# Reworking the high/low split of x: x_hi by a rounding copy from x_sb, a check of its low bits, and a new Pool schedule for the split

A Trainium2 kernel in raw Bass, reviewed for correctness before it was run.

## The reference

~~~python
import numpy as np
import jax
import jax.numpy as jnp
def _softmax(x, axis=-1):
    return jax.nn.softmax(x, axis=axis)
def _gelu(x):
    return jax.nn.gelu(x, approximate=True)
def _silu(x):
    return jax.nn.silu(x)
def _sigmoid(x):
    return jax.nn.sigmoid(x)
def _layernorm(x, axis=-1, eps=1e-05):
    m = jnp.mean(x, axis=axis, keepdims=True)
    v = jnp.var(x, axis=axis, keepdims=True)
    return (x - m) / jnp.sqrt(v + eps)
def _scatter_add(tgt, idx, src, axis=0):
    return tgt.at[idx].add(src)
def _segment_sum(src, seg, n):
    return jax.ops.segment_sum(src, seg, n)
kernel_name = 'mk_adj_resnorm_d1_adj_r2_f619af'
def setup_inputs(seed: int=0):
    np.random.seed(seed)
    _w = jnp.asarray
    def _rec_inputs():
        import jax
        import jax.numpy as jnp
        _gk = jax.random.key(seed)
        x = -0.0002928 + 1 * jax.random.normal(jax.random.fold_in(_gk, 1), (8, 1024, 128), jnp.float32)
        _w = (1.0 + jnp.arange(1024, dtype=jnp.float32)) ** (-0.5)
        _w = _w / _w.mean()
        _pij = jnp.clip(0.015625 * _w[:, None] * _w[None, :], 0.0, 1.0)
        _a = jax.random.uniform(jax.random.fold_in(_gk, 2), (8, 1024, 1024)) < _pij
        adj = _a.astype(jnp.int32)
        return (x, adj)
    x, adj = _rec_inputs()
    def _L0_gnn_setup():
        import jax, jax.numpy as jnp
        import numpy as np
        B, N, D_IN, D_OUT, R = (8, 1024, 128, 128, 4)
        key = jax.random.key(seed)
        k1, k2, k3, k4 = jax.random.split(key, 4)
        x = jax.random.normal(k1, (B, N, D_IN), dtype=jnp.float32)
        adj = jnp.zeros((1,), dtype=jnp.float32)
        relation = jax.random.randint(k2, (B, N, N), 0, R + 1, dtype=jnp.int32)
        weight = jax.random.normal(k3, (R, D_IN, D_OUT), dtype=jnp.float32) * 0.05
        bias = jax.random.normal(k4, (D_OUT,), dtype=jnp.float32) * 0.05
        return {'x': x, 'adj': adj, 'relation': relation, 'weight': weight, 'bias': bias}
    _L0_gnn_all = _L0_gnn_setup()
    _L0_gnn_in = {k: v for k, v in _L0_gnn_all.items() if k in ('adj', 'weight', 'bias')}
    del _L0_gnn_all
    return {'x': x, 'adj': adj, 'L0_gnn_adj': _L0_gnn_in['adj'], 'L0_gnn_weight': _L0_gnn_in['weight'], 'L0_gnn_bias': _L0_gnn_in['bias']}
def reference(x, adj, L0_gnn_adj, L0_gnn_weight, L0_gnn_bias):
    import jax
    import jax.numpy as jnp
    def _L0_gnn_ref(x, adj, relation, weight, bias):
        import jax, jax.numpy as jnp
        import numpy as np
        B, N, D_IN, D_OUT, R = (8, 1024, 128, 128, 4)
        rel_ids = jnp.arange(1, weight.shape[0] + 1, dtype=relation.dtype)
        masks = (relation[None] == rel_ids[:, None, None, None]).astype(x.dtype)
        h = jnp.einsum('rbnm,bmd->rbnd', masks, x)
        y = jnp.einsum('rbnd,rdo->bno', h, weight)
        return y + bias
    x = _layernorm(x + _L0_gnn_ref(x, L0_gnn_adj, adj, L0_gnn_weight, L0_gnn_bias), axis=-1)
    return x
_drawn_inputs = setup_inputs
def setup_inputs(seed=0):
    import zlib
    import numpy as np
    out = dict(_drawn_inputs(seed))
    spreads = {}
    factors = {}
    for name, (base, spread) in spreads.items():
        noise = np.random.default_rng([zlib.crc32(name.encode()), seed]).standard_normal(out[name].shape)
        drawn = base * np.exp(spread * noise) if base else spread * noise
        out[name] = jnp.asarray(drawn.astype(out[name].dtype))
    for name, factor in factors.items():
        out[name] = (out[name] * factor).astype(out[name].dtype)
    return out
~~~

## The kernel before

This version passed the check below.

~~~python
import concourse.bass as bass
from concourse import mybir
from contextlib import ExitStack
WORD = 4
CH = 4
SET = 60.0
CAP = 2.0
FULL = 2048.5
TOP_BITS = 0xFFFFF000
def relational_layer(nc, x, adj, weight, bias, out):
    fp32, fp32r, bf16 = mybir.dt.float32, mybir.dt.float32r, mybir.dt.bfloat16
    code = mybir.dt.float8e5
    i32, u32, u8 = mybir.dt.int32, mybir.dt.uint32, mybir.dt.uint8
    ALU, ACT, AX = mybir.AluOpType, mybir.ActivationFunctionType, mybir.AxisListType
    B, N, D = x.shape
    R = weight.shape[0]
    P = 128
    TILES = N // P
    J = N // (WORD * P)
    O = TILES // CH
    OP = O * P
    HT = 2 * O
    UNITS = CH * B
    HALVES = 2 * B
    NADJ = 8
    NX = 4
    NMASK = 4
    NMT = 4
    NTOTAL = 3
    NBANK = 3
    NTP = 3
    NY = 2
    BANK = 512
    EPS = 1e-5
    LAST = B - 1
    PARTS = (0, 32, 64)
    x_p = x.rearrange("b (p t) d -> b p (t d)", p=P)
    out_p = out.rearrange("b (p t) d -> b p (t d)", p=P)
    adj_p = adj.rearrange("b (p c o) m -> b c p (o m)", p=P, c=CH)
    ctx = ExitStack()
    with ctx:
        def sb(name, shape, dt):
            return ctx.enter_context(nc.sbuf_tensor(name, shape, dt))
        def pb(name, shape, dt):
            return ctx.enter_context(nc.psum_tensor(name, shape, dt))
        def sem(name):
            return ctx.enter_context(nc.semaphore(name))
        adj_sb = sb("adj_sb", [P, NADJ, O * N], i32)
        mask = sb("mask", [P, NMASK, O * N], u8)
        maskT = sb("maskT", [P, NMT, J, WORD, OP], fp32r)
        counts = sb("counts", [P, UNITS], fp32)
        x_sb = sb("x_sb", [P, NX, TILES, D], fp32)
        x_top = sb("x_top", [P, TILES, D], u32)
        x_hi = sb("x_hi", [P, 2, TILES, D], fp32r)
        x_lo = sb("x_lo", [P, 2, TILES, D], fp32r)
        h_sb = sb("h_sb", [P, 2, HT, P], fp32)
        w_sb = sb("w_sb", [P, R, D], fp32)
        bias_rows = sb("bias_rows", [P, D], fp32)
        bias_rest = sb("bias_rest", [P, D], fp32)
        bias_fine = sb("bias_fine", [P, D], fp32)
        bias_parts = sb("bias_parts", [P, D], bf16)
        spread = sb("spread", [P, P], bf16)
        identity = sb("identity", [P, P], fp32)
        ones = sb("ones", [P, P], fp32)
        power = sb("power", [P, TILES], fp32)
        eps = sb("eps", [P, TILES], fp32)
        total = sb("total", [P, NTOTAL, TILES, D], fp32)
        stats = sb("stats", [P, 2, TILES, 6], fp32)
        mean_var = sb("mean_var", [P, 2, TILES, 2], fp32)
        var_eps = sb("var_eps", [P, 2, TILES], fp32)
        minus_mean = sb("minus_mean", [P, 2, TILES], fp32)
        scale = sb("scale", [P, 2, TILES], fp32)
        shift = sb("shift", [P, 2, TILES], fp32)
        out_sb = sb("out_sb", [P, B, TILES, D], fp32)
        above = sb("above", [P, 2], fp32)
        warm = sb("warm", [P, BANK], bf16)
        scratch = sb("scratch", [P, R * CH + 2], fp32)
        act_scratch = sb("act_scratch", [P, R * CH + 1], fp32)
        flag = sb("flag", [1, 1], i32)
        h_all = adj_sb[:, CH:CH + 2].rearrange("d n w -> d (n w)").bitcast(fp32).rearrange(
            "d (r t p) -> d r t p", r=R, t=TILES)
        h_ps = pb("h_ps", [P, NBANK, BANK], fp32)
        y_ps = pb("y_ps", [P, NY, HT, D], fp32)
        tp_ps = pb("tp_ps", [P, NTP, BANK], fp32)
        weights_loaded = sem("weights_loaded")
        bias_cleared = sem("bias_cleared")
        bias_loaded = sem("bias_loaded")
        bias_split = sem("bias_split")
        const_set = sem("const_set")
        warm_set = sem("warm_set")
        scratch_set = sem("scratch_set")
        x_loaded = [sem(f"x_loaded{s}") for s in range(NX)]
        adj_loaded = [sem(f"adj_loaded{s}") for s in range(NADJ)]
        masked = sem("masked")
        turned = sem("turned")
        expanded = sem("expanded")
        topped = sem("topped")
        hi_made = sem("hi_made")
        lo_made = sem("lo_made")
        multiplied = sem("multiplied")
        h_copied = sem("h_copied")
        projected = sem("projected")
        added = sem("added")
        measured = sem("measured")
        aggregated = sem("aggregated")
        var_ready = sem("var_ready")
        negated = sem("negated")
        scaled = sem("scaled")
        shifted = sem("shifted")
        normed = sem("normed")
        act_normed = sem("act_normed")
        stored = sem("stored")
        flag_step = sem("flag_step")
        flag_counted = sem("flag_counted")
        flag_ready = sem("flag_ready")
        g_loaded = sem("g_loaded")
        g_topped = sem("g_topped")
        g_split = sem("g_split")
        g_masked = sem("g_masked")
        g_turned = sem("g_turned")
        g_expanded = sem("g_expanded")
        g_multiplied = sem("g_multiplied")
        g_h_copied = sem("g_h_copied")
        g_projected = sem("g_projected")
        g_added = sem("g_added")
        g_measured = sem("g_measured")
        g_aggregated = sem("g_aggregated")
        g_var_ready = sem("g_var_ready")
        g_scaled = sem("g_scaled")
        g_normed = sem("g_normed")
        g_stored = sem("g_stored")
        ALL = slice(0, TILES)
        HALF = [slice(0, HT), slice(HT, TILES)]
        QUARTER = [slice(c * O, (c + 1) * O) for c in range(CH)]
        def flat(tiles):
            return tiles.rearrange("p t d -> p (t d)")
        def upper(values):
            return values.bitcast(bf16).rearrange("p (d two) -> p two d", two=2)[:, 1, :]
        def load_adj(eng, b, ch, slot, done):
            eng.dma_start(adj_sb[:, slot], adj_p[b, ch]).then_inc(done, 16)
        def load_x(eng, b, slot, done):
            eng.dma_start(flat(x_sb[:, slot]), x_p[b]).then_inc(done, 16)
        def store(eng, b, place, tiles, done):
            eng.dma_start(out_p[b][:, tiles.start * D:tiles.stop * D], flat(out_sb[:, place, tiles])).then_inc(done, 16)
        def take_top(x_slot, done):
            nc.vector.tensor_scalar(flat(x_top[:, :]), flat(x_sb[:, x_slot]).bitcast(u32), TOP_BITS, None,
                                    ALU.bitwise_and).then_inc(done, 1)
        def take_lo(eng, x_slot, slot, done):
            eng.tensor_tensor(flat(x_lo[:, slot]), flat(x_sb[:, x_slot]), flat(x_top[:, :]).bitcast(fp32),
                              ALU.subtract).then_inc(done, 1)
        def turn_words(of, bank, done):
            words = of.bitcast(fp32).rearrange("p (o k j) -> p o j k", o=O, j=J)
            for j in range(J):
                for o in range(O):
                    place = (j * O + o) * P
                    last = nc.tensor.transpose(tp_ps[:, bank, place:place + P], words[:, o, j], identity[:, :])
            last.then_inc(done, 1)
        def turned_codes(bank):
            return tp_ps[:, bank].bitcast(code).rearrange("k (j q e) -> k j e q", j=J, e=WORD)
        def part_products(part, slot, places, bank, first, last_part):
            n = (places.stop - places.start) * OP
            for t in range(TILES):
                last = nc.tensor.matmul(h_ps[:, bank, 0:n], (x_hi, x_lo)[part][:, slot, t, :],
                                        maskT[:, places, t // WORD, t % WORD, :],
                                        start=(first and t == 0), stop=(last_part and t == TILES - 1))
            return last
        def spread_bias(y, tiles):
            n = tiles.stop - tiles.start
            nc.tensor.matmul(y[:, 0:n, :], spread[:, :], bias_parts[:, :].unsqueeze(1).to_broadcast([P, n, D]),
                             start=True, stop=False)
        def project(h_of, y, relations, tiles, done, by):
            for n, s in enumerate(range(tiles.start, tiles.stop)):
                for r in range(relations):
                    last = nc.tensor.matmul(y[:, n, :], h_of(r)[:, s], w_sb[:, r, :], start=False,
                                            stop=(r == relations - 1 and s == tiles.stop - 1))
            last.then_inc(done, by)
        def measure_rows(slot, place, tiles, done, by):
            for s in range(tiles.start, tiles.stop):
                last = nc.vector.bn_stats(stats[:, slot, s, :], total[:, place, s, :])
            last.then_inc(done, by)
        def aggregate_rows(slot, tiles, done, by):
            for s in range(tiles.start, tiles.stop):
                last = nc.vector.bn_aggr(mean_var[:, slot, s, :], stats[:, slot, s, :])
            last.then_inc(done, by)
        def lift_variance(slot, tiles, done, by):
            n = tiles.stop - tiles.start
            nc.vector.tensor_tensor(var_eps[:, slot, tiles], mean_var[:, slot, tiles, 1], eps[:, 0:n], ALU.add).then_inc(done, by)
        def row_scales(slot, tiles, done, by):
            nc.gpsimd.tensor_tensor(scale[:, slot, tiles], var_eps[:, slot, tiles], power[:, tiles], ALU.pow).then_inc(done, by)
        def normalize(b, slot, place, tiles, done, by):
            for s in tiles:
                last = nc.vector.scalar_tensor_tensor(out_sb[:, b, s, :], total[:, place, s, :], mean_var[:, slot, s, 0:1],
                                                      scale[:, slot, s:s + 1].to_broadcast([P, D]), ALU.subtract, ALU.mult)
            last.then_inc(done, by)
        block = ctx.enter_context(nc.Block())
        @block.sync
        def _(sp):
            def load_unit(u):
                if u >= NADJ:
                    sp.wait_ge(masked, u - NADJ + 1)
                load_adj(sp, u // CH, u % CH, u % NADJ, adj_loaded[u % NADJ])
            def load_batch(b):
                if b >= NX:
                    sp.wait_ge(added, CH * (b - NX + 1))
                load_x(sp, b, b % NX, x_loaded[b % NX])
            load_unit(0)
            load_batch(0)
            for u in range(1, UNITS):
                load_unit(u)
                if u % CH == (2 if u >= CH else 3) and u // CH + 1 < B:
                    load_batch(u // CH + 1)
            for b in range(LAST):
                sp.wait_ge(normed, CH * (b + 1))
                sp.wait_ge(act_normed, CH * (b + 1))
                store(sp, b, b, ALL, stored)
            sp.wait_ge(normed, CH * LAST + 2)
            sp.wait_ge(act_normed, CH * LAST + 2)
            store(sp, LAST, LAST, HALF[0], stored)
            for c in range(2):
                sp.wait_ge(normed, CH * LAST + 3 + c)
                sp.wait_ge(act_normed, CH * LAST + 3)
                store(sp, LAST, LAST, QUARTER[2 + c], stored)
            sp.wait_ge(flag_ready, 1)
            again = sp.value_load(flag[0:1, 0:1], min_val=0, max_val=P)
            sp.wait_ge(stored, 16 * (LAST + 3))
            with sp.If(again > 0):
                sp.dma_start(w_sb[:, 1:R, :], weight[1:R].rearrange("r d o -> d r o")).then_inc(weights_loaded, 16)
                sp.sem_inc(g_stored, 16)
                with sp.Fori(0, B) as b:
                    sp.wait_ge(g_stored, 16 * (b + 1))
                    load_x(sp, b, 0, g_loaded)
                    for ch in range(CH):
                        load_adj(sp, b, ch, ch, g_loaded)
                    sp.wait_ge(g_normed, b + 1)
                    store(sp, b, 0, ALL, g_stored)
                sp.wait_ge(g_stored, 16 * (B + 1))
            sp.end_ifs()
        @block.gpsimd
        def _(pool):
            nc.gpsimd.memset(warm[:, :], 0.0).then_inc(warm_set, 1)
            nc.gpsimd.memset(bias_rows[:, :], 0.0).then_inc(bias_cleared, 1)
            nc.gpsimd.memset(ones[:, :], 1.0).then_inc(const_set, 1)
            pool.wait_ge(const_set, 1)
            nc.gpsimd.affine_select(identity[:, :], ones[:, :], [[-1, P]], ALU.is_equal, 0.0, base=0,
                                    channel_multiplier=1).then_inc(const_set, 1)
            nc.gpsimd.memset(power[:, :], -0.5).then_inc(const_set, 1)
            nc.gpsimd.memset(eps[:, :], EPS).then_inc(const_set, 1)
            nc.gpsimd.memset(spread[:, :], 1.0).then_inc(const_set, 1)
            nc.gpsimd.memset(bias_parts[:, :], 0.0).then_inc(bias_split, 1)
            def split_bias():
                pool.wait_ge(bias_loaded, 16 * len(PARTS))
                nc.gpsimd.tensor_tensor(bias_rest[:, :], bias_rows[:, :], upper(bias_rows[:, :]),
                                        ALU.subtract).then_inc(bias_split, 1)
                pool.wait_ge(bias_split, 2)
                nc.gpsimd.tensor_tensor(bias_fine[:, :], bias_rest[:, :], upper(bias_rest[:, :]),
                                        ALU.subtract).then_inc(bias_split, 1)
            def hi(b):
                pool.wait_ge(topped, b + 1)
                if b >= 2:
                    pool.wait_ge(multiplied, CH * (b - 1))
                nc.gpsimd.tensor_copy(flat(x_hi[:, b % 2]), flat(x_top[:, :]).bitcast(fp32)).then_inc(hi_made, 1)
            def lo(b):
                take_lo(nc.gpsimd, b % NX, b % 2, lo_made)
            def scales(b, tiles, count, by):
                pool.wait_ge(var_ready, count)
                if b >= 2:
                    pool.wait_ge(normed, CH * (b - 1))
                    pool.wait_ge(act_normed, CH * (b - 1))
                nc.gpsimd.tensor_scalar(minus_mean[:, b % 2, tiles], mean_var[:, b % 2, tiles, 0], -1.0, 0.0,
                                        ALU.mult, ALU.add).then_inc(negated, by)
                row_scales(b % 2, tiles, scaled, by)
                pool.wait_ge(scaled, count)
                pool.wait_ge(negated, count)
                nc.gpsimd.tensor_tensor(shift[:, b % 2, tiles], minus_mean[:, b % 2, tiles], scale[:, b % 2, tiles],
                                        ALU.mult).then_inc(shifted, by)
            def scales_half(hf):
                scales(hf // 2, HALF[hf % 2], 2 * (hf + 1), 2)
            hi(0)
            split_bias()
            for b in range(B):
                if b + 1 < B:
                    hi(b + 1)
                if b >= 1:
                    scales_half(2 * b - 1)
                if b + 1 < B:
                    lo(b + 1)
                scales_half(2 * b)
            scales(LAST, QUARTER[2], 2 * (HALVES - 1) + 1, 1)
            pool.wait_ge(var_ready, 2 * HALVES)
            row_scales(LAST % 2, QUARTER[3], scaled, 1)
            pool.wait_ge(flag_ready, 1)
            again = pool.value_load(flag[0:1, 0:1], min_val=0, max_val=P)
            with pool.If(again > 0):
                with pool.Fori(0, B) as b:
                    pool.wait_ge(g_topped, b + 1)
                    take_lo(nc.gpsimd, 0, 0, g_split)
                    nc.gpsimd.tensor_copy(flat(x_hi[:, 0]), flat(x_top[:, :]).bitcast(fp32)).then_inc(g_split, 1)
                    pool.wait_ge(g_var_ready, b + 1)
                    row_scales(0, ALL, g_scaled, 1)
            pool.end_ifs()
        @block.scalar
        def _(act):
            def expand(u):
                act.wait_ge(turned, u + 1)
                if u >= NMT:
                    act.wait_ge(multiplied, u - NMT + 1)
                nc.scalar.activation(maskT[:, u % NMT], turned_codes(u % NTP), ACT.Copy,
                                     accum_out=counts[:, u:u + 1]).then_inc(expanded, 1)
            def copy_half(hf):
                act.wait_ge(multiplied, 2 * (hf + 1))
                if hf >= 2:
                    act.wait_ge(projected, 2 * (hf - 1))
                nc.scalar.activation(h_sb[:, hf % 2].rearrange("d t p -> d (t p)"), h_ps[:, hf % NBANK],
                                     ACT.Copy).then_inc(h_copied, 2)
            def copy_quarter(hf, c):
                act.wait_ge(multiplied, 2 * hf + c + 1)
                if hf >= 2:
                    act.wait_ge(projected, 2 * (hf - 1))
                nc.scalar.activation(h_sb[:, hf % 2, QUARTER[c]].rearrange("d t p -> d (t p)"),
                                     h_ps[:, (hf + c) % NBANK, 0:OP], ACT.Copy).then_inc(h_copied, 1)
            def finish(b, tiles, count, by):
                act.wait_ge(shifted, count)
                for s in tiles:
                    last = nc.scalar.activation(out_sb[:, b, s, :], total[:, b % NTOTAL, s, :], ACT.Identity,
                                                bias=shift[:, b % 2, s:s + 1], scale=scale[:, b % 2, s:s + 1])
                last.then_inc(act_normed, by)
            def finish_half(hf):
                finish(hf // 2, range(HT * (hf % 2) + 1, HT * (hf % 2) + HT, O), 2 * (hf + 1), 2)
            act.wait_ge(bias_cleared, 1)
            for q in PARTS:
                act.dma_start(bias_rows[q:q + 1, :], bias.unsqueeze(0)).then_inc(bias_loaded, 16)
            act.dma_start(w_sb[:, 0, :], weight[0]).then_inc(weights_loaded, 16)
            expand(0)
            expand(1)
            copy_quarter(0, 0)
            expand(2)
            copy_quarter(0, 1)
            expand(3)
            expand(4)
            copy_half(1)
            expand(5)
            for hf in range(2, HALVES - 1):
                if hf > 2:
                    copy_half(hf - 1)
                expand(2 * hf + 2)
                expand(2 * hf + 3)
                if hf >= 3:
                    finish_half(hf - 3)
            copy_half(HALVES - 2)
            finish_half(HALVES - 4)
            copy_quarter(HALVES - 1, 0)
            finish_half(HALVES - 3)
            copy_quarter(HALVES - 1, 1)
            finish_half(HALVES - 2)
            finish(LAST, (HT + 1,), 2 * (HALVES - 1) + 1, 1)
            act.wait_ge(scratch_set, 1)
            act.wait_ge(flag_ready, 1)
            again = act.value_load(flag[0:1, 0:1], min_val=0, max_val=P)
            with act.If(again > 0):
                with act.Fori(0, B) as b:
                    for r in range(R):
                        for half in range(2):
                            for ch in (2 * half, 2 * half + 1):
                                k = CH * R * b + CH * r + ch
                                act.wait_ge(g_turned, k + 1)
                                if r > 0:
                                    act.wait_ge(g_multiplied, 2 * R * b + 2 * r + half - 1)
                                nc.scalar.copy(act_scratch[:, CH * r + ch + 1:CH * r + ch + 2], act_scratch[:, 0:1])
                                nc.scalar.activation(maskT[:, ch], turned_codes(ch % NTP), ACT.Copy).then_inc(g_expanded, 1)
                            act.wait_ge(g_multiplied, 2 * R * b + 2 * r + half + 1)
                            nc.scalar.copy(h_all[:, r, HALF[half]].rearrange("d t p -> d (t p)"),
                                           h_ps[:, half]).then_inc(g_h_copied, 1)
            act.end_ifs()
        @block.vector
        def _(dve):
            nc.vector.memset(act_scratch[:, :], 0.0).then_inc(scratch_set, 1)
            def convert(u):
                dve.wait_ge(adj_loaded[u % NADJ], 16 * (u // NADJ + 1))
                if u >= NMASK:
                    dve.wait_ge(turned, u - NMASK + 1)
                nc.vector.tensor_scalar(mask[:, u % NMASK], adj_sb[:, u % NADJ].bitcast(u32), CAP, SET,
                                        ALU.min, ALU.mult).then_inc(masked, 1)
            def top(b):
                dve.wait_ge(x_loaded[b % NX], 16 * (b // NX + 1))
                if b >= 1:
                    dve.wait_ge(hi_made, b)
                    dve.wait_ge(lo_made, b)
                take_top(b % NX, topped)
            def add(b, y, tiles, count, by):
                dve.wait_ge(projected, count)
                if b >= NTOTAL:
                    dve.wait_ge(act_normed, CH * (b - NTOTAL + 1))
                nc.vector.tensor_tensor(total[:, b % NTOTAL, tiles], y, x_sb[:, b % NX, tiles], ALU.add).then_inc(added, by)
            def measure(b, tiles, count, by):
                dve.wait_ge(added, count)
                measure_rows(b % 2, b % NTOTAL, tiles, measured, by)
            def variances(b, tiles, count, by):
                if count == 2:
                    dve.wait_ge(const_set, 5)
                dve.wait_ge(measured, count)
                aggregate_rows(b % 2, tiles, aggregated, by)
                dve.wait_ge(aggregated, count)
                lift_variance(b % 2, tiles, var_ready, by)
            def finish(b, tiles, count, by):
                dve.wait_ge(scaled, count)
                normalize(b, b % 2, b % NTOTAL, tiles, normed, by)
            def add_half(hf):
                add(hf // 2, y_ps[:, hf % NY], HALF[hf % 2], 2 * (hf + 1), 2)
            def measure_half(hf):
                if hf >= 4:
                    dve.wait_ge(shifted, 2 * (hf - 3))
                measure(hf // 2, HALF[hf % 2], 2 * (hf + 1), 2)
                variances(hf // 2, HALF[hf % 2], 2 * (hf + 1), 2)
            def finish_half(hf):
                finish(hf // 2, range(HT * (hf % 2), HT * (hf % 2) + HT, O), 2 * (hf + 1), 2)
            def add_quarter(c):
                add(LAST, y_ps[:, (1 + c) % NY, 0:O], QUARTER[2 + c], 2 * (HALVES - 1) + c + 1, 1)
            def measure_quarter(c):
                count = 2 * (HALVES - 1) + c + 1
                measure(LAST, QUARTER[2 + c], count, 1)
                variances(LAST, QUARTER[2 + c], count, 1)
            def finish_quarter(c, tiles):
                finish(LAST, tiles, 2 * (HALVES - 1) + c + 1, 1)
            def find_others():
                dve.wait_ge(expanded, UNITS)
                nc.vector.reduce_max(above[:, 0:1], counts[:, :], AX.X).then_inc(flag_step, 1)
                dve.wait_ge(flag_step, 1)
                nc.vector.tensor_scalar(above[:, 1:2], above[:, 0:1], FULL, None, ALU.is_gt).then_inc(flag_step, 1)
            def place_bias():
                dve.wait_ge(bias_split, 3)
                for q, part in zip(PARTS, (bias_rows, bias_rest, bias_fine)):
                    last = nc.vector.tensor_copy(bias_parts[q:q + 1, :], upper(part[q:q + 1, :]))
                last.then_inc(bias_split, 1)
            convert(0)
            top(0)
            dve.wait_ge(topped, 1)
            take_lo(nc.vector, 0, 0, lo_made)
            convert(1)
            convert(2)
            place_bias()
            convert(3)
            top(1)
            convert(4)
            convert(5)
            for hf in range(1, HALVES - 1):
                for u in (2 * hf + 4, 2 * hf + 5):
                    if u < UNITS:
                        convert(u)
                if hf % 2 == 0 and hf // 2 + 1 < B:
                    top(hf // 2 + 1)
                add_half(hf - 1)
                measure_half(hf - 1)
                if hf >= 2:
                    finish_half(hf - 2)
            find_others()
            add_half(HALVES - 2)
            measure_half(HALVES - 2)
            finish_half(HALVES - 3)
            dve.wait_ge(flag_counted, 1)
            nc.vector.tensor_copy(flag[:, :], tp_ps[0:1, 0, 0:1]).then_inc(flag_ready, 1)
            add_quarter(0)
            measure_quarter(0)
            finish_half(HALVES - 2)
            add_quarter(1)
            measure_quarter(1)
            finish_quarter(0, (HT,))
            finish_quarter(1, (HT + O, HT + O + 1))
            dve.wait_ge(flag_ready, 1)
            again = dve.value_load(flag[0:1, 0:1], min_val=0, max_val=P)
            with dve.If(again > 0):
                with dve.Fori(0, B) as b:
                    dve.wait_ge(g_loaded, 16 * (1 + CH) * (b + 1))
                    nc.vector.memset(scratch[:, 0:1], 0.0)
                    take_top(0, g_topped)
                    for r in range(R):
                        for ch in range(CH):
                            if r > 0:
                                dve.wait_ge(g_turned, CH * R * b + CH * r + ch - CH + 1)
                                nc.vector.memset(scratch[:, CH * r + ch:CH * r + ch + 1], 0.0)
                            nc.vector.tensor_scalar(mask[:, ch], adj_sb[:, ch], float(r + 1), SET, ALU.is_equal,
                                                    ALU.mult).then_inc(g_masked, 1)
                    dve.wait_ge(g_projected, 2 * (b + 1))
                    for half in range(2):
                        last = nc.vector.tensor_tensor(total[:, 0, HALF[half]], y_ps[:, half], x_sb[:, 0, HALF[half]], ALU.add)
                    last.then_inc(g_added, 1)
                    dve.wait_ge(g_added, b + 1)
                    measure_rows(0, 0, ALL, g_measured, 1)
                    dve.wait_ge(g_measured, b + 1)
                    nc.vector.memset(scratch[:, R * CH:R * CH + 1], 0.0)
                    aggregate_rows(0, ALL, g_aggregated, 1)
                    dve.wait_ge(g_aggregated, b + 1)
                    lift_variance(0, ALL, g_var_ready, 1)
                    dve.wait_ge(g_scaled, b + 1)
                    normalize(0, 0, 0, range(TILES), g_normed, 1)
            dve.end_ifs()
        @block.tensor
        def _(pe):
            def turn(u):
                pe.wait_ge(masked, u + 1)
                if u >= NTP:
                    pe.wait_ge(expanded, u - NTP + 1)
                turn_words(mask[:, u % NMASK], u % NTP, turned)
            def project_half(hf):
                if hf >= NY:
                    pe.wait_ge(added, 2 * (hf - NY + 1))
                spread_bias(y_ps[:, hf % NY], HALF[0])
                pe.wait_ge(h_copied, 2 * (hf + 1))
                project(lambda r: h_sb[:, hf % 2], y_ps[:, hf % NY], 1, HALF[0], projected, 2)
            def project_quarter(hf, c):
                pe.wait_ge(added, 2 * (hf - 1 + c))
                spread_bias(y_ps[:, (1 + c) % NY], QUARTER[0])
                pe.wait_ge(h_copied, 2 * hf + c + 1)
                project(lambda r: h_sb[:, hf % 2], y_ps[:, (1 + c) % NY], 1, QUARTER[c], projected, 1)
            def hi_products(hf):
                b = hf // 2
                place = 2 * hf % NMT
                pe.wait_ge(expanded, 2 * hf + 2)
                pe.wait_ge(hi_made, b + 1)
                if hf >= NBANK:
                    pe.wait_ge(h_copied, 2 * (hf - NBANK + 1))
                part_products(0, b % 2, slice(place, place + 2), hf % NBANK, True, False)
            def lo_products(hf):
                b = hf // 2
                place = 2 * hf % NMT
                pe.wait_ge(lo_made, b + 1)
                part_products(1, b % 2, slice(place, place + 2), hf % NBANK, False, True).then_inc(multiplied, 2)
            def hi_quarter(hf, c):
                place = (2 * hf + c) % NMT
                pe.wait_ge(expanded, 2 * hf + c + 1)
                pe.wait_ge(hi_made, hf // 2 + 1)
                part_products(0, hf // 2 % 2, slice(place, place + 1), (hf + c) % NBANK, True, False)
            def lo_quarter(hf, c):
                place = (2 * hf + c) % NMT
                pe.wait_ge(lo_made, hf // 2 + 1)
                part_products(1, hf // 2 % 2, slice(place, place + 1), (hf + c) % NBANK, False, True).then_inc(multiplied, 1)
            def keep_warm(times):
                for _ in range(times):
                    nc.tensor.matmul(h_ps[:, NBANK - 1, :], warm[:, 0:P], warm[:, :], start=True, stop=True)
            pe.wait_ge(warm_set, 1)
            keep_warm(12)
            pe.wait_ge(const_set, 5)
            turn(0)
            keep_warm(8)
            hi_quarter(0, 0)
            turn(1)
            lo_quarter(0, 0)
            turn(2)
            hi_quarter(0, 1)
            lo_quarter(0, 1)
            turn(3)
            pe.wait_ge(weights_loaded, 16)
            pe.wait_ge(bias_split, 4)
            project_half(0)
            keep_warm(4)
            hi_products(1)
            turn(4)
            lo_products(1)
            turn(5)
            project_half(1)
            turn(6)
            for hf in range(2, HALVES - 1):
                hi_products(hf)
                if 2 * hf + 3 < UNITS:
                    turn(2 * hf + 3)
                if hf > 2:
                    project_half(hf - 1)
                lo_products(hf)
                if 2 * hf + 4 < UNITS:
                    turn(2 * hf + 4)
            hi_quarter(HALVES - 1, 0)
            project_half(HALVES - 2)
            lo_quarter(HALVES - 1, 0)
            hi_quarter(HALVES - 1, 1)
            pe.wait_ge(flag_step, 2)
            nc.tensor.matmul(tp_ps[0:1, 0, 0:1], above[:, 1:2], ones[:, 0:1], start=True, stop=True).then_inc(flag_counted, 1)
            project_quarter(HALVES - 1, 0)
            lo_quarter(HALVES - 1, 1)
            project_quarter(HALVES - 1, 1)
            pe.wait_ge(flag_ready, 1)
            again = pe.value_load(flag[0:1, 0:1], min_val=0, max_val=P)
            with pe.If(again > 0):
                pe.wait_ge(weights_loaded, 32)
                with pe.Fori(0, B) as b:
                    for r in range(R):
                        for half in range(2):
                            for ch in (2 * half, 2 * half + 1):
                                k = CH * R * b + CH * r + ch
                                pe.wait_ge(g_masked, k + 1)
                                if ch >= NTP:
                                    pe.wait_ge(g_expanded, k - NTP + 1)
                                elif r > 0:
                                    pe.wait_ge(g_expanded, k - ch)
                                turn_words(mask[:, ch], ch % NTP, g_turned)
                            pe.wait_ge(g_split, 2 * (b + 1))
                            pe.wait_ge(g_expanded, CH * R * b + CH * r + 2 * half + 2)
                            if r > 0:
                                pe.wait_ge(g_h_copied, 2 * R * b + 2 * r + half - 1)
                            part_products(0, 0, slice(2 * half, 2 * half + 2), half, True, False)
                            part_products(1, 0, slice(2 * half, 2 * half + 2), half, False, True).then_inc(g_multiplied, 1)
                    pe.wait_ge(g_h_copied, 2 * R * (b + 1))
                    for half in range(2):
                        spread_bias(y_ps[:, half], HALF[0])
                        project(lambda r: h_all[:, r], y_ps[:, half], R, HALF[half], g_projected, 1)
            pe.end_ifs()
_INS = ['x', 'adj', 'L0_gnn_weight', 'L0_gnn_bias']
def kernel(**inputs):
    import numpy as _np
    import concourse.bacc as _bacc
    from concourse import mybir as _mybir
    from concourse.bass_utils import run_bass_kernel_spmd as _run
    nc = _bacc.Bacc("TRN2", target_bir_lowering=False, num_devices=1)
    arrays, args = {}, []
    for name in _INS:
        a = _np.ascontiguousarray(inputs[name])
        arrays[f"in_{name}_dram"] = a
        args.append(nc.dram_tensor(f"in_{name}_dram", a.shape, _mybir.dt.from_np(a.dtype), kind="ExternalInput").ap())
    x = inputs['x']
    out = nc.dram_tensor("out_0_dram", x.shape, _mybir.dt.from_np(_np.dtype(x.dtype)), kind="ExternalOutput").ap()
    relational_layer(nc, *args, out)
    r = _run(nc, [arrays], core_ids=[0])
    return r.results[0]["out_0_dram"]
~~~

## The change

The split of x into two fp32r parts no longer masks the top bits into `x_top`. `x_hi` is copied straight from `x_sb`, so the write to fp32r does the rounding, and `x_lo` is the difference between x and that result. GpSimd takes over the split for every batch after the first, which removes a Vector pass per batch and lets `lo` follow `hi` directly. A one-time check on the first two batches takes the low twelve bits of `x_hi` and adds their maximum to `eps`, so an unrounded copy would show in the output.

~~~diff
--- before.py
+++ after.py
@@ -49,9 +49,10 @@
         mask = sb("mask", [P, NMASK, O * N], u8)
         maskT = sb("maskT", [P, NMT, J, WORD, OP], fp32r)
         counts = sb("counts", [P, UNITS], fp32)
         x_sb = sb("x_sb", [P, NX, TILES, D], fp32)
-        x_top = sb("x_top", [P, TILES, D], u32)
+        low_bits = sb("low_bits", [P, 2 * TILES * D], u32)
+        low_most = sb("low_most", [P, 1], fp32)
         x_hi = sb("x_hi", [P, 2, TILES, D], fp32r)
         x_lo = sb("x_lo", [P, 2, TILES, D], fp32r)
         h_sb = sb("h_sb", [P, 2, HT, P], fp32)
         w_sb = sb("w_sb", [P, R, D], fp32)
@@ -93,9 +94,9 @@
         adj_loaded = [sem(f"adj_loaded{s}") for s in range(NADJ)]
         masked = sem("masked")
         turned = sem("turned")
         expanded = sem("expanded")
-        topped = sem("topped")
+        low_found = sem("low_found")
         hi_made = sem("hi_made")
         lo_made = sem("lo_made")
         multiplied = sem("multiplied")
         h_copied = sem("h_copied")
@@ -113,9 +114,9 @@
         flag_step = sem("flag_step")
         flag_counted = sem("flag_counted")
         flag_ready = sem("flag_ready")
         g_loaded = sem("g_loaded")
-        g_topped = sem("g_topped")
+        g_hi_made = sem("g_hi_made")
         g_split = sem("g_split")
         g_masked = sem("g_masked")
         g_turned = sem("g_turned")
         g_expanded = sem("g_expanded")
@@ -141,13 +142,10 @@
         def load_x(eng, b, slot, done):
             eng.dma_start(flat(x_sb[:, slot]), x_p[b]).then_inc(done, 16)
         def store(eng, b, place, tiles, done):
             eng.dma_start(out_p[b][:, tiles.start * D:tiles.stop * D], flat(out_sb[:, place, tiles])).then_inc(done, 16)
-        def take_top(x_slot, done):
-            nc.vector.tensor_scalar(flat(x_top[:, :]), flat(x_sb[:, x_slot]).bitcast(u32), TOP_BITS, None,
-                                    ALU.bitwise_and).then_inc(done, 1)
         def take_lo(eng, x_slot, slot, done):
-            eng.tensor_tensor(flat(x_lo[:, slot]), flat(x_sb[:, x_slot]), flat(x_top[:, :]).bitcast(fp32),
+            eng.tensor_tensor(flat(x_lo[:, slot]), flat(x_sb[:, x_slot]), flat(x_hi[:, slot]).bitcast(fp32),
                               ALU.subtract).then_inc(done, 1)
         def turn_words(of, bank, done):
             words = of.bitcast(fp32).rearrange("p (o k j) -> p o j k", o=O, j=J)
             for j in range(J):
@@ -254,13 +252,15 @@
                 pool.wait_ge(bias_split, 2)
                 nc.gpsimd.tensor_tensor(bias_fine[:, :], bias_rest[:, :], upper(bias_rest[:, :]),
                                         ALU.subtract).then_inc(bias_split, 1)
             def hi(b):
-                pool.wait_ge(topped, b + 1)
+                pool.wait_ge(x_loaded[b % NX], 16 * (b // NX + 1))
                 if b >= 2:
                     pool.wait_ge(multiplied, CH * (b - 1))
-                nc.gpsimd.tensor_copy(flat(x_hi[:, b % 2]), flat(x_top[:, :]).bitcast(fp32)).then_inc(hi_made, 1)
+                nc.gpsimd.tensor_copy(flat(x_hi[:, b % 2]), flat(x_sb[:, b % NX])).then_inc(hi_made, 1)
             def lo(b):
+                pool.wait_ge(hi_made, b + 1)
+                pool.wait_ge(masked, 2 * CH * b - 2)
                 take_lo(nc.gpsimd, b % NX, b % 2, lo_made)
             def scales(b, tiles, count, by):
                 pool.wait_ge(var_ready, count)
                 if b >= 2:
@@ -274,28 +274,25 @@
                 nc.gpsimd.tensor_tensor(shift[:, b % 2, tiles], minus_mean[:, b % 2, tiles], scale[:, b % 2, tiles],
                                         ALU.mult).then_inc(shifted, by)
             def scales_half(hf):
                 scales(hf // 2, HALF[hf % 2], 2 * (hf + 1), 2)
-            hi(0)
             split_bias()
             for b in range(B):
                 if b + 1 < B:
                     hi(b + 1)
+                    lo(b + 1)
                 if b >= 1:
                     scales_half(2 * b - 1)
-                if b + 1 < B:
-                    lo(b + 1)
                 scales_half(2 * b)
             scales(LAST, QUARTER[2], 2 * (HALVES - 1) + 1, 1)
             pool.wait_ge(var_ready, 2 * HALVES)
             row_scales(LAST % 2, QUARTER[3], scaled, 1)
             pool.wait_ge(flag_ready, 1)
             again = pool.value_load(flag[0:1, 0:1], min_val=0, max_val=P)
             with pool.If(again > 0):
                 with pool.Fori(0, B) as b:
-                    pool.wait_ge(g_topped, b + 1)
+                    pool.wait_ge(g_hi_made, b + 1)
                     take_lo(nc.gpsimd, 0, 0, g_split)
-                    nc.gpsimd.tensor_copy(flat(x_hi[:, 0]), flat(x_top[:, :]).bitcast(fp32)).then_inc(g_split, 1)
                     pool.wait_ge(g_var_ready, b + 1)
                     row_scales(0, ALL, g_scaled, 1)
             pool.end_ifs()
         @block.scalar
@@ -379,14 +376,17 @@
                 if u >= NMASK:
                     dve.wait_ge(turned, u - NMASK + 1)
                 nc.vector.tensor_scalar(mask[:, u % NMASK], adj_sb[:, u % NADJ].bitcast(u32), CAP, SET,
                                         ALU.min, ALU.mult).then_inc(masked, 1)
-            def top(b):
-                dve.wait_ge(x_loaded[b % NX], 16 * (b // NX + 1))
-                if b >= 1:
-                    dve.wait_ge(hi_made, b)
-                    dve.wait_ge(lo_made, b)
-                take_top(b % NX, topped)
+            def find_low_bits():
+                dve.wait_ge(hi_made, 2)
+                nc.vector.tensor_scalar(low_bits[:, :], x_hi[:, :].rearrange("p s t d -> p (s t d)").bitcast(u32), ~TOP_BITS & 0xFFFFFFFF, None,
+                                        ALU.bitwise_and).then_inc(low_found, 1)
+                dve.wait_ge(low_found, 1)
+                nc.vector.reduce_max(low_most[:, :], low_bits[:, :], AX.X).then_inc(low_found, 1)
+                dve.wait_ge(low_found, 2)
+                nc.vector.tensor_tensor(eps[:, :], eps[:, :], low_most[:, :].to_broadcast([P, TILES]), ALU.add).then_inc(low_found, 1)
+                dve.wait_ge(low_found, 3)
             def add(b, y, tiles, count, by):
                 dve.wait_ge(projected, count)
                 if b >= NTOTAL:
                     dve.wait_ge(act_normed, CH * (b - NTOTAL + 1))
@@ -396,8 +396,10 @@
                 measure_rows(b % 2, b % NTOTAL, tiles, measured, by)
             def variances(b, tiles, count, by):
                 if count == 2:
                     dve.wait_ge(const_set, 5)
+                if count == 2:
+                    find_low_bits()
                 dve.wait_ge(measured, count)
                 aggregate_rows(b % 2, tiles, aggregated, by)
                 dve.wait_ge(aggregated, count)
                 lift_variance(b % 2, tiles, var_ready, by)
@@ -431,24 +433,22 @@
                 for q, part in zip(PARTS, (bias_rows, bias_rest, bias_fine)):
                     last = nc.vector.tensor_copy(bias_parts[q:q + 1, :], upper(part[q:q + 1, :]))
                 last.then_inc(bias_split, 1)
             convert(0)
-            top(0)
-            dve.wait_ge(topped, 1)
+            dve.wait_ge(x_loaded[0], 16)
+            nc.vector.tensor_copy(flat(x_hi[:, 0]), flat(x_sb[:, 0])).then_inc(hi_made, 1)
+            dve.wait_ge(hi_made, 1)
             take_lo(nc.vector, 0, 0, lo_made)
             convert(1)
             convert(2)
             place_bias()
             convert(3)
-            top(1)
             convert(4)
             convert(5)
             for hf in range(1, HALVES - 1):
                 for u in (2 * hf + 4, 2 * hf + 5):
                     if u < UNITS:
                         convert(u)
-                if hf % 2 == 0 and hf // 2 + 1 < B:
-                    top(hf // 2 + 1)
                 add_half(hf - 1)
                 measure_half(hf - 1)
                 if hf >= 2:
                     finish_half(hf - 2)
@@ -470,9 +470,9 @@
             with dve.If(again > 0):
                 with dve.Fori(0, B) as b:
                     dve.wait_ge(g_loaded, 16 * (1 + CH) * (b + 1))
                     nc.vector.memset(scratch[:, 0:1], 0.0)
-                    take_top(0, g_topped)
+                    nc.vector.tensor_copy(flat(x_hi[:, 0]), flat(x_sb[:, 0])).then_inc(g_hi_made, 1)
                     for r in range(R):
                         for ch in range(CH):
                             if r > 0:
                                 dve.wait_ge(g_turned, CH * R * b + CH * r + ch - CH + 1)
@@ -590,9 +590,9 @@
                                     pe.wait_ge(g_expanded, k - NTP + 1)
                                 elif r > 0:
                                     pe.wait_ge(g_expanded, k - ch)
                                 turn_words(mask[:, ch], ch % NTP, g_turned)
-                            pe.wait_ge(g_split, 2 * (b + 1))
+                            pe.wait_ge(g_split, b + 1)
                             pe.wait_ge(g_expanded, CH * R * b + CH * r + 2 * half + 2)
                             if r > 0:
                                 pe.wait_ge(g_h_copied, 2 * R * b + 2 * r + half - 1)
                             part_products(0, 0, slice(2 * half, 2 * half + 2), half, True, False)
~~~

## The check

The check is the build for the chip, then a run in the instruction-level simulator with its race detector on. The run must end, and the outputs must be finite and agree with the reference within bounds. The ways it can end:

A. it passes
B. a data race: two accesses to the same memory (SBUF, PSUM or DRAM) that nothing orders, a PSUM bank conflict among them
C. a semaphore race: a wait that different increments can meet, or an increment or clear that is not ordered with a wait and can change what the wait sees
D. deadlock or hang: instructions wait on each other for ever, whether the build finds the cycle, the simulator stops, or the run times out
E. NaN or inf turns up in an output or on the way
F. wrong values: finite, but they differ from the reference by more than the check allows
G. a read of memory that was never written or still holds another tile's data, or an access out of bounds
H. the build refuses the kernel: no space, an operand or instruction that the hardware rules do not allow, or a check of the builder such as low-precision accumulation
I. the chip stops the program with an error

## The review, before the run

The riskiest line is the new wait in `lo(b)`: `pool.wait_ge(masked, 2 * CH * b - 2)`. With CH = 4 the targets are 6, 14, 22, 30, 38, 46 and 54 for b = 1 to 7. `masked` rises by 1 per `convert`, and UNITS = 32, so it can never pass 32. `lo(5)` and later calls are unsatisfiable whatever the schedule.

A cycle closes earlier than that.
- Pool runs `hi(1), lo(1), scales_half(0)`, then `hi(2), lo(2), scales_half(1), scales_half(2)`.
- `lo(1)` needs 6. The converts before the main Vector loop supply exactly 6, so it passes.
- `lo(2)` needs 14, which means units 12 and 13. Vector converts those at hf = 4.
- At hf = 3 Vector has converted units 0 to 11, so `masked` is 12. It then reaches `finish_half(1)`, which waits `scaled >= 4`.
- The second pair of `scaled` increments comes from `scales_half(1)`, which sits behind `lo(2)` on Pool.

Pool therefore waits for Vector and Vector waits for Pool. PE, Scalar and SP soon starve behind them. In the old order `lo` had no wait on `masked`.

The second doubtful place is `hi_made`, which now has two writers. Vector increments it for batch 0 and Pool increments it from `hi(1)` onward. `hi(1)` waits only on `x_loaded[1]`, after `split_bias`. SP issues that load without any wait on Vector, so nothing orders Pool's increment after Vector's. Both `dve.wait_ge(hi_made, 1)` and PE's `pe.wait_ge(hi_made, hf // 2 + 1)` with hf = 0 could be met by the wrong copy. In practice x[1] is queued behind three more adjacency loads, so Vector's increment comes first. A detector that compares an increment with earlier waits may still report it, and would do so before the stall.

`lo_made` also has two writers, but they are ordered. `lo(1)` waits `masked >= 6`, and `convert(5)` follows the batch 0 `take_lo` on Vector.

Checked and found safe:
- `find_low_bits` reads both `x_hi` slots after `hi_made >= 2`. Pool's `hi(2)` overwrites slot 0 only after `scales_half(0)`, which waits for the `var_ready` that Vector raises after the check.
- `x_hi` and `x_lo` reuse: `pool.wait_ge(multiplied, CH * (b - 1))` covers the products of batch b-2, and `lo` follows it on Pool.
- `x_sb` reuse: `added` for batch b-4 implies projected, multiplied, `lo_made` and `hi_made` for that batch, so the Pool reads are done.
- `eps`: Pool's memset is covered by `const_set >= 5`. The in-place add and later reads are on Vector, with `low_found >= 3` between them.
- `low_found` rises 1, 2, 3 on one engine, with a wait after each step.
- SBUF: `low_bits` takes 8 KiB in place of the 4 KiB of `x_top`. The total is about 199 KiB per partition, under the roughly 208 KiB that the Trainium skill's page "SBUF — State Buffer" gives as usable.
- PSUM use is unchanged.
- Fallback path: `g_split` now rises once per batch and PE waits `b + 1`, which matches. `g_hi_made` is raised and awaited once per batch.

Numerics: if a write to fp32r clears the low twelve bits, then `low_most` is 0, `eps` is unchanged and `x_lo` carries the rest. If it does not, up to 4095 is added to `eps` and every row is wrong. The Trainium skill's "DMA: Bandwidth & Descriptors" says a float32r destination of a DMA always casts, which hints at rounding but does not settle it for engine copies. The run should stall before any output can be compared.

Least trust: the target in `lo(b)`, which agrees with the schedule only at b = 1.

A 1%, B 3%, C 37%, D 53%, E 1%, F 3%, G 0%, H 2%, I 0%.

Forecast: D.

## The result

The version failed with a semaphore race.

~~~text
SemaphoreRace: Pool (I-223) increments semaphore 123:hi_made from 1 to 2 and is not ordered after DVE (I-767)'s wait for it >= 1, which can be met by DVE (I-765) (incremented it to 1) and also by this update: on hardware the wait may pass after either.
~~~

## The repair

A later version passed the same check. Against the failing version:

~~~diff
--- before.py
+++ after.py
@@ -254,12 +254,14 @@
                                         ALU.subtract).then_inc(bias_split, 1)
             def hi(b):
                 pool.wait_ge(x_loaded[b % NX], 16 * (b // NX + 1))
-                if b >= 2:
+                if b == 1:
+                    pool.wait_ge(lo_made, 1)
+                else:
                     pool.wait_ge(multiplied, CH * (b - 1))
                 nc.gpsimd.tensor_copy(flat(x_hi[:, b % 2]), flat(x_sb[:, b % NX])).then_inc(hi_made, 1)
             def lo(b):
                 pool.wait_ge(hi_made, b + 1)
-                pool.wait_ge(masked, 2 * CH * b - 2)
+                pool.wait_ge(masked, CH * b + 2)
                 take_lo(nc.gpsimd, b % NX, b % 2, lo_made)
             def scales(b, tiles, count, by):
                 pool.wait_ge(var_ready, count)
~~~

## Which parts matter

Each of these was run through the same check:

- only the part of the repair at lines 257 to 257 (from `if b >= 2:`) of the failing version: deadlocked ("DeadlockException: Deadlock detected! / simulate(): machine quiescent with 26 timeline(s) still parked — deadlock: /   core 0 I-1541: parked on DeviceAcquire { device: Engine { engine: PE, component: WAIT_STAGE }, role: OTHER, parts: DeviceParts { mask: 65535, mode: 0 } }")
- only the part of the repair at lines 262 to 262 (from `pool.wait_ge(masked, 2 * CH * b - 2)`) of the failing version: failed with a semaphore race, as before

## Why

The race is on `hi_made`, which gained a second writer. Before the change every increment of `hi_made` came from `hi(b)` on Pool. Now Vector makes the first one, with `nc.vector.tensor_copy(flat(x_hi[:, 0]), flat(x_sb[:, 0])).then_inc(hi_made, 1)`, and Pool makes the rest from `hi(1)` on. Vector then waits `dve.wait_ge(hi_made, 1)` before its `take_lo` of batch 0.

Pool reaches `hi(1)` after `split_bias()`, which waits only on the bias loads and on Pool's own `bias_split` steps. In `hi(1)` the branch `if b >= 2:` is false, so the only wait is `pool.wait_ge(x_loaded[b % NX], 16 * (b // NX + 1))`, that is, x[1] loaded. SP issues that load without waiting for Vector.

Nothing therefore puts Pool's increment after Vector's wait for 1. In the run Vector's copy came first, and Pool moved the count "from 1 to 2". In another order Pool's increment alone could satisfy Vector's wait while the copy of batch 0 was unfinished. That is the tool's message.

The old code had this order through `topped`. `hi(1)` waited `topped` at 2, and `top(1)` stood after Vector's `take_lo` for batch 0. Deleting `topped` deleted that edge.

The part at line 257 removes the race: for b == 1, `pool.wait_ge(lo_made, 1)`. Until then only Vector's `take_lo` can raise `lo_made`, and that `take_lo` stands after the wait on `hi_made`. Pool's increment now follows Vector's increment and its wait in every order, so this cures the race. Pool cannot run ahead to satisfy PE's wait for 1 either. The `else` changes nothing, since `hi` is called only for b = 1 to 7.

With that part alone the run deadlocks, so the version held a second, independent fault, in `pool.wait_ge(masked, 2 * CH * b - 2)`. `lo(2)` needs 14.

- Vector, in code order: six converts before the loop, then two per trip. At hf = 3 `masked` is 12, and Vector then stops in `finish_half(1)`, which waits `scaled` at 4. Units 12 and 13 are converted only at hf = 4.
- Pool, in code order: `lo(2)` stands before `scales_half(1)`, which brings `scaled` to 4.

Pool waits for Vector at `lo(2)` and Vector waits for Pool at `finish_half(1)`. From b = 5 the target is 38 or more, above the 32 increments that exist.

The part at line 262 sets `CH * b + 2`: 6, 10, 14, up to 30 at b = 7. Vector has made 4b + 2 converts once those that open trip hf = 2b - 2 are done (at b = 1, the six before the loop), before it needs anything from Pool behind `lo(b)`. That ends the cycle. Alone it leaves the race as before, because at b = 1 both formulas give 6 and `hi(1)` is untouched.

Neither part of the repair touches the low-bits check, the edit of `eps` or the fallback path.

The evidence does not settle two things. The deadlock report prints only a parked PE instruction, so the Pool and Vector cycle is counted from the code. Whether `lo` needs any wait on `masked` in the repaired version is not run; its reuse of `x_lo` is already covered by the `multiplied` wait in `hi`.

## On a chip

By the code, the race could do harm: if Pool's copy finished first, Vector's `take_lo` and PE's first products could start on an unfinished `x_hi` slot 0, and the Trainium skill's page "VectorE: DVE Perf Modes" reports stale reads between two Vector instructions with no semaphore between them. The later load of x[1] makes that order unlikely but does not exclude it. The hidden deadlock would hang a chip as well, by the count of `masked`; neither was run on one.

## The review in hindsight

The review named the cause of the race in full: two writers of `hi_made`, with nothing ordering Pool's increment after Vector's. It then chose D, at 53% against 37% for C.

The step that went wrong is the weight put on "In practice x[1] is queued behind three more adjacency loads, so Vector's increment comes first." That is an argument from timing, and the check asks what is ordered. In the run Vector's increment did come first, and the report was made all the same.

The review even wrote that a detector "would do so before the stall". `hi(1)` runs before `lo(2)` on Pool, so with no ordering edge found, the race had to be ranked as the first failure. "Least trust" should have gone to `hi_made`.

The deadlock analysis was sound. The run with only the part at line 257 did deadlock, and the cycle at `lo(2)` with a target of 14 against a count of 12 agrees with the code.

## What to carry to other kernels

When one step of a series moves to another engine and still raises the same semaphore, that semaphore gains a second writer. For each wait on it, find the edge that keeps the other engine's increment from coming first; the likely arrival order of loads is not such an edge. When a semaphore is deleted, list what it ordered besides its own data. Where two faults are found, ask which one the run reaches first, and put every target that is a formula of the trip number against the increments made by that trip and against the total.
